# A change to a kernel

A Trainium2 kernel in raw Bass. Each change is traced through the code before it is run; then its result is given, and at the end why.

## The inputs

From the reference program:

~~~python
kernel_name = 'mk_flamingo_gated_d1_seqx_r4_f5b802'
~~~

The reference program's inputs, by name, type and shape:

~~~text
x: float32 [4, 512, 512]
ctx_512: float32 [4, 512, 128]
g_xattn: float32 [1]
g_ffn: float32 [1]
L0_xattn_Wq: float32 [128, 128]
L0_xattn_Wk: float32 [128, 128]
L0_xattn_gamma_raw: float32 []
L0_ffn_gate_w: float32 [8, 512]
L0_ffn_w1: float32 [8, 1024, 512]
L0_ffn_w2: float32 [8, 512, 1024]
L0_ffn_w3: float32 [8, 1024, 512]
~~~

## The kernel

This version passes the check below. Parts that the changes do not touch are left out, as marked.

~~~python
from contextlib import ExitStack
import concourse.bass as bass
from concourse import mybir
F32 = mybir.dt.float32
F32R = mybir.dt.float32r
BF16 = mybir.dt.bfloat16
F16 = mybir.dt.float16
I8 = mybir.dt.int8
I32 = mybir.dt.int32
U32 = mybir.dt.uint32
ALU = mybir.AluOpType
ACT = mybir.ActivationFunctionType
AX = mybir.AxisListType
P = 128
B, N, D = 4, 512, 512
TOKENS = B * N
TB = N // P
TILES = B * TB
HALF = TILES // 2
KTH = int(N * 0.3)
SIM_SCALE = 1.0 / (32.0 ** 0.5 * 4.0)
EPS = 1e-5
E, I = 8, 1024
DC = D // P
IC = I // P
COLS = 512
PAIR = 2 * TB
PICKS = 2 * PAIR
EARLY, WRITTEN = 1, 2
PER = TOKENS // P + EARLY
PLACES = E * PER
REGION = PER * P
META, TOKEN, SCALE, SHIFT = D, D + E, D + E + 1, D + E + 2
ROW = D + E + 3
GROUPS, OPS, OPW = 3, 4, 1024
SEARCH = 4
ON_VECTOR = 3
WINDOW = 8
AIM = KTH - (WINDOW + 1) / 2
NEWTON = 180.5
BIG = 3.0e38
WORK_END = 2064
SCRATCH = TB * N + 2 * N
WARM = 10
MOST_BLOCKS = 2 * TOKENS // P + E + WRITTEN
def build(nc, x, xT, ctxT, wq_rows, wk_rows, gateT, weights, gains, out):
    found = nc.dram_tensor("found", (P + TOKENS, ROW), F32).ap()
# ... lines 48 to 53 left out
    with stack:
        def sb(name, shape, dt=F32, on=stack):
            return on.enter_context(nc.sbuf_tensor(name, shape, dt))
        def sem(name):
            return stack.enter_context(nc.semaphore(name))
        raw = sb("raw", [P, GROUPS, OPS * OPW])
# ... lines 60 to 73 left out
        part1 = ExitStack()
        front = sb("front", [P, TILES * N + 4096 + WORK_END], F32, part1)
        S = front[:, 0:TILES * N].rearrange("p (t n) -> p t n", n=N)
        work = front[:, TILES * N:TILES * N + 4096 + WORK_END]
        xb = sb("xb", [P, B, TB, D], F32, part1)
        scratch = sb("scratch", [P, SCRATCH], F32, part1)
        wq = sb("wq", [P, P], F32, part1)
        wk = sb("wk", [P, P], F32, part1)
        gate_w = sb("gate_w", [P, DC, E], F32, part1)
        gate_c = sb("gate_c", [P, DC, E], F32, part1)
        row_sum = sb("row_sum", [P, TILES], F32, part1)
        minus_mean = sb("minus_mean", [P, B, TB], F32, part1)
        spread = sb("spread", [P, TILES], F32, part1)
        gap = sb("gap", [P, PAIR], F32, part1)
        upper = sb("upper", [P, P], BF16, part1)
        ones_b = sb("ones_b", [P, P], BF16, part1)
        ones_f = sb("ones_f", [P, 1], F32, part1)
        gain_in = sb("gain_in", [P, 3], F32, part1)
        gain = sb("gain", [P, 6], F32, part1)
        tanh_x, gamma, tanh_f, c1, c2, neg_c1 = (gain[:, k:k + 1] for k in range(6))
        small = sb("small", [P, 16], F32, part1)
        sim_mv = sb("sim_mv", [P, TILES, 2], F32, part1)
        sim_sd = sb("sim_sd", [P, TILES], F32, part1)
        half_pow = sb("half_pow", [P, TILES], F32, part1)
        rsqrt_pow = sb("rsqrt_pow", [P, TB], F32, part1)
        low = sb("low", [P, TILES, 2], F32, part1)
# ... lines 100 to 111 left out
        rank8 = sb("rank8", [P, TILES, 8], F32, part1)
        pick = sb("pick", [P, TILES, 8], F32, part1)
        thr = sb("thr", [P, TILES], F32, part1)
        settled = sb("settled", [P, 1], F32, part1)
        settled_i = sb("settled_i", [P, 1], I32, part1)
        max8 = sb("max8", [P, 8], F32, part1)
        ln_stats = sb("ln_stats", [P, TB, 6], F32, part1)
        ln_mv = sb("ln_mv", [P, B, TB, 2], F32, part1)
        ln_v = sb("ln_v", [P, 2, B, TB], F32, part1)
        ln_r = sb("ln_r", [P, 2, B, TB], F32, part1)
        ln_m = sb("ln_m", [P, 2, B, TB], F32, part1)
        ln_s = sb("ln_s", [P, B, TB], F32, part1)
        ln_o = sb("ln_o", [P, 2, B, TB], F32, part1)
        score, place = top8[:, 0:PAIR, :], top8[:, PAIR:2 * PAIR, :]
        best = sb("best", [P, PAIR, 8], F32, part1)
# ... lines 127 to 134 left out
        before = sb("before", [P, 3, E], BF16, part1)
# ... lines 136 to 161 left out
        xT_hi = sb("xT_hi", [P, DC, P], F32R)
        xT_lo = sb("xT_lo", [P, DC, P], F32R)
        act_g = sb("act_g", [P, 2, COLS])
        h = sb("h", [P, 2, COLS])
# ... lines 166 to 172 left out
        ctx_sb = work[:, 0:2048].rearrange("p (b n) -> p b n", b=B)
        base_score = wk[:, :].rearrange("p (t e) -> p t e", e=E)
        wqk = scratch[:, 0:P]
        ones = scratch[:, P:2 * P]
        sim_stats = scratch[:, 2 * P:2 * P + 6 * TILES].rearrange("p (b i s) -> p b i s", b=B, s=6)
        pad = scratch[:, 512:512 + ROW]
        xT_in_raw = [raw[:, 1, DC * N * k:DC * N * (k + 1)].rearrange("p (c n) -> p c n", c=DC) for k in range(2)]
        QT = [work[:, 2048 + N * k:2048 + N * (k + 1)] for k in range(2)]
        flags = [work[:, 3072 + 256 * k:3328 + 256 * k].bitcast(BF16) for k in range(ON_VECTOR)]
        signs = [work[:, 3840 + 128 * k:3968 + 128 * k].bitcast(I8) for k in range(2 * (HALF - ON_VECTOR))]
        IN_WORK = (4096 + WORK_END) // N
        masked = [work[:, N * k:N * (k + 1)] for k in range(IN_WORK)]
        masked += [scratch[:, N * k:N * (k + 1)] for k in range(TILES - IN_WORK)]
        below = [raw[:, 2, 128 * k:128 * (k + 1)].bitcast(I8) for k in range(TILES)]
        left_over = masked[TILES - 1]
        A = [work[:, 2048 * k:2048 * (k + 1)].rearrange("p (i n) -> p i n", i=TB) for k in range(2)]
        routing = [scratch, xb[:, 2:4, :, :].rearrange("p b i n -> p (b i n)")]
        SLOTS = PICKS * P // 2
        in_slot = [r[:, 0:SLOTS].bitcast(F16).rearrange("p (m s) -> p m s", s=P) for r in routing]
        in_column = [r[:, SLOTS:SLOTS + PICKS * PLACES // 2].bitcast(F16).rearrange("p (m c) -> p m c", m=PICKS) for r in routing]
# ... lines 193 to 196 left out
        token_i = meta[:, :, :, TOKEN - D].bitcast(I32)
        even = [S[:, TB * k:TB * (k + 1), :] for k in (0, 1, 2, 1)]
        bank = [stack.enter_context(nc.psum_tensor(f"bank{k}", [P, COLS], F32)) for k in range(8)]
        GATE, UP, Y_BANK, X_BANK = (0, 2), (1, 3), 7, 6
        H_BANK = (4, 5)
        X_FIRST = 0
        base_ps = bank[7][:, 256:256 + TILES * E].rearrange("p (t e) -> p t e", e=E)
        gate_ps = bank[6][:, 64:64 + E]
        settled_ps = bank[6][0:1, 64:65]
        scores_ps = [bank[k][:, 128:128 + PAIR * E].rearrange("p (i e) -> p i e", e=E) for k in (7, 5)]
        rank_ps = [bank[k][:, 0:PAIR * E].rearrange("p (i e) -> p i e", e=E) for k in (7, 5)]
        early_ps = bank[7][:, PAIR * E:PAIR * E + 1]
        total_ps = bank[5][:, PAIR * E:PAIR * E + E]
        early_row_ps = bank[7][:, 96:98]
        turned_ps = [bank[k][0:E, :] for k in (4, 6, 4, 6)]
        rows_ps = bank[6][:, 0:PLACES]
        wqk_in, gate_in, gain_in_s = sem("wqk_in"), sem("gate_in"), sem("gain_in_s")
        ctx_in = [sem(f"ctx_in{b}") for b in range(B)]
        x_in = [sem(f"x_in{b}") for b in range(B)]
        xT_in = [sem(f"xT_in{b}") for b in range(B)]
        raw_in = [sem(f"raw_in{q}") for q in range(GROUPS)]
        raw_in_0 = [sem(f"raw_in_0_{q}") for q in range(GROUPS)]
# ... lines 219 to 223 left out
        probe_set = [sem("probe_set0"), sem("probe_set1")]
        act_counted = [sem("act_counted0"), sem("act_counted1")]
        probe_final, masked_set = sem("probe_final"), sem("masked_set")
        top8_set, half_counted, all_counted = sem("top8_set"), sem("half_counted"), sem("all_counted")
        settled_set, settled_mm, thr_set = sem("settled_set"), sem("settled_mm"), sem("thr_set")
        gains_act, gains_set = sem("gains_act"), sem("gains_set")
        ln1_stats, base_set = sem("ln1_stats"), sem("base_set")
        ln1_set, ln2_set, pads_in, blank_in = sem("ln1_set"), sem("ln2_set"), sem("pads_in"), sem("blank_in")
        sig_set, A_set, AA_mm, x1_set = sem("sig_set"), sem("A_set"), sem("AA_mm"), sem("x1_set")
        x1_stored = [sem(f"x1_stored{b}") for b in range(B)]
        x1_found, meta_found = [sem(f"x1_found{b}") for b in range(B)], [sem(f"meta_found{q}") for q in range(2)]
        scores_mm, meta_set = sem("scores_mm"), sem("meta_set")
        turned_mm, turned_out = sem("turned_mm"), sem("turned_out")
        gate_sums, gate_set, base_mm, base_out, even_out = sem("gate_sums"), sem("gate_set"), sem("base_mm"), sem("base_out"), sem("even_out")
        ones_set, mean_set, spread_set = sem("ones_set"), sem("mean_set"), sem("spread_set")
        lead_set, share_set, mask_set, rank_mm = sem("lead_set"), sem("share_set"), sem("mask_set"), sem("rank_mm")
# ... lines 240 to 251 left out
        def entry(eng, row, e, least, most):
            return eng.value_load(table[0:1, bass.ds(e + row * E, 1)], min_val=least, max_val=most)
        def blocks(eng, e):
            first = entry(eng, 0, e, 0, MOST_BLOCKS - 1)
            end = entry(eng, 1, e, 1, MOST_BLOCKS)
            return eng.Fori(first, end)
        block = stack.enter_context(nc.Block())
        @block.sync
        def _(sp):
            sp.dma_start(wq[:, :], wq_rows).then_inc(wqk_in, 16)
            sp.dma_start(wk[:, :], wk_rows).then_inc(wqk_in, 16)
            for b in range(B):
                sp.dma_start(ctx_sb[:, b, :], ctxT[:, b, :]).then_inc(ctx_in[b], 16)
            sp.dma_start(gate_w[:, :, :], gateT).then_inc(gate_in, 16)
            for b in range(B):
                sp.dma_start(xb[:, b, :, :], x_tiles[b]).then_inc(x_in[b], 16)
            def load_xT(b):
                sp.dma_start(xT_in_raw[b % 2], xT[b]).then_inc(xT_in[b], 16)
            load_xT(0)
            load_xT(1)
            sp.dma_start(raw[:, 0, :], w_groups[0, 0]).then_inc(raw_in_0[0], 16)
            sp.wait_ge(consts, 1)
            sp.dma_start(found[P + PAIR * P:P + TOKENS, :].rearrange("(i p) d -> p i d", p=P),
                         pad.unsqueeze(1).to_broadcast([P, PAIR, ROW])).then_inc(blank_in, 16)
            for b in range(2, B):
                sp.wait_ge(base_mm, b - 1)
                load_xT(b)
            sp.wait_ge(base_mm, B)
            sp.dma_start(raw[:, 1, :], w_groups[0, 1]).then_inc(raw_in_0[1], 16)
            sp.wait_ge(all_counted, 1)
            sp.dma_start(raw[:, 2, :], w_groups[0, 2]).then_inc(raw_in_0[2], 16)
            def store_x1(b):
                sp.wait_ge(x1_set, TB * (b + 1))
                if b >= 2:
                    sp.wait_ge(blank_in, 16)
                sp.dma_start(found_x[b], xb[:, b, :, :]).then_inc(x1_found[b], 16)
                sp.dma_start(out_tiles[b], xb[:, b, :, :]).then_inc(x1_stored[b], 16)
            def store_meta(q):
                sp.wait_ge(meta_set, q + 1)
                sp.dma_start(found_meta[q], meta[:, 2 * q:2 * q + 2, :, :].rearrange("p b i n -> p (b i) n")).then_inc(meta_found[q], 16)
            store_x1(0)
            store_x1(1)
            store_meta(0)
            sp.wait_ge(xtile_in, 16)
            store_x1(2)
            store_x1(3)
            store_meta(1)
            def next_weights(e):
                for q in range(GROUPS):
                    next_weights_of(e, q)
            def next_weights_of(e, q):
                sp.wait_ge(lo_set[q], OPS * e + OPS)
                sp.dma_start(raw[:, q, :], w_groups[bass.ds(e + 1, 1), q, :, :].squeeze(0)).then_inc(raw_in[q], 16)
            sp.wait_ge(xtile_in, 32)
            next_weights_of(0, 0)
            next_weights_of(0, 1)
            sp.wait_ge(xtile_in, 48)
            next_weights_of(0, 2)
            with sp.Fori(1, E - 1) as e:
                next_weights(e)
        @block.gpsimd
        def _(pool):
            nc.gpsimd.memset(half_pow[:, :], 0.5)
            nc.gpsimd.memset(rsqrt_pow[:, :], -0.5)
            nc.gpsimd.memset(ident[:, :], 0.0)
            nc.gpsimd.memset(no_shift[:, :], 0)
            nc.gpsimd.memset(upper[:, :], 1.0)
            nc.gpsimd.memset(ones_b[:, :], 1.0)
            nc.gpsimd.memset(ones_f[:, :], 1.0)
            nc.gpsimd.memset(pad, 0.0)
            nc.gpsimd.memset(before[:, 0, :], 0.0)
            nc.gpsimd.memset(ones, 1.0).then_inc(ones_set, 1)
            nc.gpsimd.iota(rank8[:, :, :], [[0, TILES], [1, 8]], 1, 0, allow_small_or_imprecise_dtypes=True)
            nc.gpsimd.iota(expert_no[:, :], [[1, E]], 0, 0, allow_small_or_imprecise_dtypes=True)
            nc.gpsimd.iota(region_row[:, :, :], [[0, PAIR], [REGION, E]], 0, 0, allow_small_or_imprecise_dtypes=True)
            nc.gpsimd.iota(token_i, [[P, TILES]], 0, 1)
# ... lines 328 to 341 left out
            pool.drain()
            nc.gpsimd.memset(small[:, 0:1], 0.0).then_inc(consts, 1)
            pool.wait_ge(consts, 1)
            pool.dma_start(out[TOKENS:TOKENS + P, :], pad[:, 0:D]).then_inc(y_added, 16)
# ... lines 346 to 352 left out
            steps = [0]
            def then(instruction):
                steps[0] += 1
                instruction.then_inc(pool_step, 1)
                pool.wait_ge(pool_step, steps[0])
            def base_scales(b):
                pool.wait_ge(ln1_stats, b + 1)
                then(nc.gpsimd.tensor_scalar(ln_v[:, 0, b, :], ln_mv[:, b, :, 1], EPS, 1.0, ALU.add, ALU.mult))
                then(nc.gpsimd.tensor_tensor(ln_r[:, 0, b, :], ln_v[:, 0, b, :], rsqrt_pow[:, :], ALU.pow))
                then(nc.gpsimd.tensor_tensor(ln_m[:, 0, b, :], ln_r[:, 0, b, :], ln_mv[:, b, :, 0], ALU.mult))
                nc.gpsimd.tensor_scalar(ln_s[:, b, :], ln_r[:, 0, b, :], c1, 1.0, ALU.mult, ALU.add)
                nc.gpsimd.tensor_scalar(ln_o[:, 0, b, :], ln_m[:, 0, b, :], neg_c1, 1.0, ALU.mult, ALU.mult).then_inc(ln1_set, 1)
            def row_scales(b):
                pool.wait_ge(spread_set, b + 1)
                then(nc.gpsimd.tensor_scalar(ln_v[:, 1, b, :], spread[:, TB * b:TB * (b + 1)], 1.0 / D, EPS, ALU.mult, ALU.add))
                then(nc.gpsimd.tensor_tensor(meta[:, b, :, SCALE - D], ln_v[:, 1, b, :], rsqrt_pow[:, :], ALU.pow))
                nc.gpsimd.tensor_tensor(meta[:, b, :, SHIFT - D], meta[:, b, :, SCALE - D], minus_mean[:, b, :], ALU.mult).then_inc(ln2_set, 1)
            def columns_of(q, picks):
# ... lines 371 to 376 left out
            def gather(at):
                nc.gpsimd.indirect_dma_start(
                    xtile[:, :], None, found, bass.IndirectOffsetOnAxis(ap=at, axis=0),
                    bounds_check=P + TOKENS - 1, oob_is_err=True,
                ).then_inc(xtile_in, 16)
            pool.wait_ge(gains_set, 1)
            for b in range(B):
                base_scales(b)
                pool.drain()
                for i in range(TB):
                    nc.gpsimd.tensor_scalar(xb[:, b, i, :], xb[:, b, i, :], ln_s[:, b, i:i + 1],
                                            ln_o[:, 0, b, i:i + 1], ALU.mult, ALU.add).then_inc(base_set, 1)
            row_scales(0)
            row_scales(1)
# ... lines 391 to 415 left out
            def add_blocks(e):
                with blocks(pool, e) as g:
                    add_y(g)
# ... lines 419 to 435 left out
        def _(pe):
            pe.wait_ge(wqk_in, 32)
            nc.tensor.matmul(bank[7][:, 0:P], wq[:, :], wk[:, :], start=True, stop=True).then_inc(wqk_mm, 1)
            def project(b):
                pe.wait_ge(ctx_in[b], 16)
                nc.tensor.matmul(bank[4 + b % 2][:, :], wqk[:, :], ctx_sb[:, b, :], start=True, stop=True).then_inc(qk_mm, 1)
            pe.wait_ge(wqk_set, 1)
            project(0)
            project(1)
            for b in range(B):
                pe.wait_ge(qk_out, b + 1)
                for i in range(TB):
                    if b > 0:
                        pe.wait_ge(sim_out, TB * (b - 1) + i + 1)
                    nc.tensor.matmul(bank[i][:, :], QT[b % 2][:, i * P:(i + 1) * P], ctx_sb[:, b, :], start=True, stop=True).then_inc(sim_mm, 1)
                if b + 2 < B:
                    project(b + 2)
            pe.wait_ge(gate_in, 16)
            pe.wait_ge(ones_set, 1)
            for c in range(DC):
                last = nc.tensor.matmul(gate_ps, ones, gate_w[:, c, :], start=(c == 0), stop=(c == DC - 1))
            last.then_inc(gate_sums, 1)
            def base_scores(b):
                pe.wait_ge(xT_in[b], 16)
                for i in range(TB):
                    for c in range(DC):
                        last = nc.tensor.matmul(base_ps[:, TB * b + i, :], xT_in_raw[b % 2][:, c, i * P:(i + 1) * P], gate_c[:, c, :],
                                                start=(c == 0), stop=(c == DC - 1))
                last.then_inc(base_mm, 1)
            pe.wait_ge(consts, 1)
            pe.wait_ge(gate_set, 1)
            for b in range(B):
                base_scores(b)
            pe.wait_ge(settled_set, 1)
            nc.tensor.matmul(settled_ps, ones_f[:, :], settled[:, :], start=True, stop=True).then_inc(settled_mm, 1)
            for _ in range(WARM):
                nc.tensor.matmul(bank[5][:, 0:P], ident[:, :], ident[:, :], start=True, stop=True)
            def add_transposed(b, tiles):
                At = A[b % 2]
                pe.wait_ge(A_set, b + 1)
                for i in tiles:
                    if b > 0:
                        pe.wait_ge(even_out, TB * (b - 1) + i + 1)
                    for j in range(TB):
                        nc.tensor.matmul(bank[i][:, j * P:(j + 1) * P], At[:, j, i * P:(i + 1) * P],
                                         ident[:, :], start=(j == 0), stop=False, is_transpose=True)
                    nc.tensor.matmul(bank[i][:, :], ident[:, :], At[:, i, :], start=False, stop=True).then_inc(AA_mm, 1)
            def even_scores(b):
                pe.wait_ge(even_out, TB * (b + 1))
                if b >= 2:
                    pe.wait_ge(turned_out, b - 1)
                for c in range(DC):
                    last = nc.tensor.matmul(turned_ps[b], gate_c[:, c, :], even[b][:, c, :], start=(c == 0), stop=(c == DC - 1))
                last.then_inc(turned_mm, 1)
            def turn_scores(b):
                pe.wait_ge(turned_out, b + 1)
                pe.wait_ge(base_out, 1)
                for i in range(TB):
                    last = nc.tensor.transpose(scores_ps[b // 2][:, b % 2 * TB + i, :], turned[b][:, i * P:(i + 1) * P], ident[0:E, 0:E])
                last.then_inc(scores_mm, 1)
            def ranks(q):
                pe.wait_ge(mask_set, q + 1)
                nc.tensor.matmul(rank_ps[q], upper[:, :], mask[:, :, :], start=True, stop=False)
                for j in range(PAIR - 1):
                    nc.tensor.matmul(rank_ps[q][:, j + 1:, :], ones_b[:, :], mask[:, j:j + 1, :].to_broadcast([P, PAIR - 1 - j, E]),
                                     start=False, stop=False)
                nc.tensor.matmul(rank_ps[q], ones_b[:, :], before[:, q:q + 1, :].to_broadcast([P, PAIR, E]), start=False, stop=True)
                if q == 0:
                    last = nc.tensor.matmul(early_ps, ones_b[:, :], before[:, 1, 0:1], start=True, stop=True)
# ... lines 505 to 521 left out
            def three(out_ap, hi, lo, hi_w, lo_w, start, stop):
                nc.tensor.matmul(out_ap, hi, hi_w, start=start, stop=False)
                nc.tensor.matmul(out_ap, lo, hi_w, start=False, stop=False)
                return nc.tensor.matmul(out_ap, hi, lo_w, start=False, stop=stop)
            def transpose_x(n, into=X_BANK):
                pe.wait_ge(xn_set, n)
                for c in range(DC):
                    last = nc.tensor.transpose(bank[into][:, c * P:(c + 1) * P], xtile[:, c * P:(c + 1) * P], ident[:, :])
                last.then_inc(xT_mm, 1)
# ... lines 531 to 538 left out
            def transpose_h(s):
                for c in range(DC):
                    last = nc.tensor.transpose(bank[H_BANK[s]][:, c * P:(c + 1) * P], h[:, s, c * P:(c + 1) * P], ident[:, :])
                last.then_inc(hT_mm[s], 1)
# ... lines 543 to 650 left out
        def _(act):
# ... lines 652 to 655 left out
            nc.scalar.activation(gamma, gain_in[:, 1:2], ACT.Sigmoid)
            nc.scalar.activation(tanh_f, gain_in[:, 2:3], ACT.Tanh).then_inc(gains_act, 1)
            act.wait_ge(wqk_mm, 1)
            nc.scalar.activation(wqk[:, :], bank[7][:, 0:P], ACT.Copy).then_inc(wqk_set, 1)
            def projected(b):
                act.wait_ge(qk_mm, b + 1)
                if b >= 2:
                    act.wait_ge(sim_mm, TB * (b - 1))
                nc.scalar.activation(QT[b % 2], bank[4 + b % 2][:, :], ACT.Copy).then_inc(qk_out, 1)
            def similar(b):
                for i in range(TB):
                    act.wait_ge(sim_mm, b * TB + i + 1)
                    nc.scalar.activation(S[:, b * TB + i, :], bank[i][:, :], ACT.Copy).then_inc(sim_out, 1)
# ... lines 669 to 688 left out
            def count_masked(t):
                return nc.scalar.activation(below[t], masked[t], ACT.Sign, bias=small[:, 6:7], scale=1.0,
                                            accum_out=act_sum[:, t:t + 1])
            def split_high(q, steps):
                for j in steps:
                    nc.scalar.activation(w_hi[q][:, j, :], raw[:, q, j * OPW:(j + 1) * OPW], ACT.Copy).then_inc(hi_set[q], 1)
            def sigmoids(b):
                if b >= 2:
                    act.wait_ge(AA_mm, TB * (b - 1))
                act.wait_ge(top8_set, TILES // 2)
                nc.scalar.activation(A[b % 2], S[:, b * TB:(b + 1) * TB, :], ACT.Sigmoid, scale=SIM_SCALE).then_inc(sig_set, 1)
            def even_rows(b, tiles=range(TB)):
                if b == 3:
                    act.wait_ge(turned_mm, 2)
                    act.wait_ge(x1_set, 2 * TB)
                for i in tiles:
                    act.wait_ge(AA_mm, TB * b + i + 1)
                    nc.scalar.activation(even[b][:, i, :], bank[i][:, :], ACT.Copy, scale=c2).then_inc(even_out, 1)
            def spreads(b):
                act.wait_ge(mean_set, b + 1)
                if b % 2 == 1:
                    act.wait_ge(spread_set, b)
                for i in range(TB):
                    t = TB * b + i
                    last = nc.scalar.activation(squares[b // 2][:, i, :], xb[:, b, i, :], ACT.Square, bias=minus_mean[:, b, i:i + 1],
                                                scale=1.0, accum_out=spread[:, t:t + 1])
                last.then_inc(spread_set, 1)
            def shares(q):
                act.wait_ge(lead_set, q + 1)
                nc.scalar.activation(share[:, :, :], lead[:, :, :], ACT.Sigmoid).then_inc(share_set, 1)
            def normal_x(n):
                act.wait_ge(xtile_in, n * 16)
                nc.scalar.activation(xtile[:, 0:D], xtile[:, 0:D], ACT.Identity, bias=xtile[:, SHIFT:SHIFT + 1],
                                     scale=xtile[:, SCALE:SCALE + 1]).then_inc(xn_set, 1)
            def x_high(n, of=X_BANK):
                act.wait_ge(xT_mm, n)
                nc.scalar.activation(xT_hi[:, :, :], bank[of][:, :].rearrange("p (c n) -> p c n", c=DC), ACT.Copy).then_inc(xhi_set, 1)
            act.wait_ge(probe_final, 1)
            for t in range(TILES):
                if t == 3 * TB:
                    act.wait_ge(half_counted, 1)
                    sigmoids(0)
                    sigmoids(1)
                act.wait_ge(masked_set, t + 1)
                last = count_masked(t)
                if t == TILES // 2 - 1:
                    last.then_inc(half_counted, 1)
            last.then_inc(all_counted, 1)
            def turned_scores(b):
                act.wait_ge(turned_mm, b + 1)
                nc.scalar.activation(turned[b], turned_ps[b], ACT.Copy).then_inc(turned_out, 1)
            even_rows(0)
            sigmoids(2)
            even_rows(1)
            sigmoids(3)
            turned_scores(0)
            spreads(0)
# ... lines 746 to 764 left out
            def silu(s, nth):
                act.wait_ge(gate_mm[s], nth)
                nc.scalar.activation(act_g[:, s, :], bank[GATE[s]][:, :], ACT.Silu).then_inc(silu_set[s], 1)
            def h_high(s, nth):
                act.wait_ge(hT_mm[s], nth)
                nc.scalar.activation(hT_hi[:, s, :], bank[H_BANK[s]][:, :], ACT.Copy).then_inc(hhi_set[s], 1)
# ... lines 771 to 779 left out
            def fresh_high(q, j, done):
                act.wait_ge(piece_done[q], done[j])
                split_high(q, [j])
# ... lines 783 to 813 left out
                        x_high(nth + 1)
                        h_high(1, nth)
                    act.nop()
        @block.vector
        def _(dve):
            V = nc.vector
            def row_moments(b, tiles):
                for i in tiles:
                    V.bn_stats(ln_stats[:, i, :], xb[:, b, i, :])
            def aggregate(b):
                dve.drain()
                for i in range(TB):
                    last = V.bn_aggr(ln_mv[:, b, i, :], ln_stats[:, i, :])
                last.then_inc(ln1_stats, 1)
                dve.drain()
            def x_stats(b):
                dve.wait_ge(x_in[b], 16)
                row_moments(b, range(TB))
                aggregate(b)
            def sim_rows(b):
                for i in range(TB):
                    dve.wait_ge(sim_out, TB * b + i + 1)
                    V.bn_stats(sim_stats[:, b, i, :], S[:, TB * b + i, :])
            def sim_spread(half):
                dve.drain()
                for t in range(half * HALF, (half + 1) * HALF):
                    last = V.bn_aggr(sim_mv[:, t, :], sim_stats[:, t // TB, t % TB, :])
                last.then_inc(sim_moments, 1)
            V.memset(low[:, :, 1], 296.6)
            V.memset(high[:, :, 1], 58.9)
            def first_probes(half):
                ts = slice(half * HALF, (half + 1) * HALF)
                dve.wait_ge(sd_set, half + 1)
                V.scalar_tensor_tensor(probe[0][:, ts, 0], sim_sd[:, ts], 0.5, sim_mv[:, ts, 0], ALU.mult, ALU.add).then_inc(probe_set[half], 1)
                V.scalar_tensor_tensor(low[:, ts, 0], sim_sd[:, ts], -0.2, sim_mv[:, ts, 0], ALU.mult, ALU.add)
                V.scalar_tensor_tensor(high[:, ts, 0], sim_sd[:, ts], 1.2, sim_mv[:, ts, 0], ALU.mult, ALU.add)
                V.tensor_scalar(slope[:, ts], sim_sd[:, ts], 1.0 / NEWTON, None, ALU.mult)
                dve.drain()
            def flag(half, k):
                for n in range(ON_VECTOR):
                    t = half * HALF + n
                    V.tensor_scalar(flags[n], S[:, t, :], probe[k % 2][:, t, 0:1], None, ALU.is_ge, ALU.add,
                                    accum_out=probe[k % 2][:, t, 1:2])
            def all_counts(half, k):
                dve.wait_ge(act_counted[half], k + 1)
                at = slice(half * HALF + ON_VECTOR, (half + 1) * HALF)
                V.tensor_scalar(probe[k % 2][:, at, 1], act_sum[:, at], -0.5, N / 2.0, ALU.mult, ALU.add)
                dve.drain()
# ... lines 862 to 871 left out
            def second_probes(half):
                ts = slice(half * HALF, (half + 1) * HALF)
                all_counts(half, 0)
                V.scalar_tensor_tensor(frac[:, :], probe[0][:, ts, 1], -AIM, slope[:, ts], ALU.add, ALU.mult)
                dve.drain()
                V.tensor_tensor(probe[1][:, ts, 0], probe[0][:, ts, 0], frac[:, :], ALU.add).then_inc(probe_set[half], 1)
                tighten(half, 0)
            def next_probes(half, k):
                ts = slice(half * HALF, (half + 1) * HALF)
                all_counts(half, k)
                tighten(half, k)
                V.tensor_tensor(span[:, :, :], low[:, ts, :], high[:, ts, :], ALU.subtract)
                dve.drain()
                V.reciprocal(inv[:, :], span[:, :, 1])
                dve.drain()
                V.scalar_tensor_tensor(frac[:, :], low[:, ts, 1], -AIM, inv[:, :], ALU.add, ALU.mult)
                dve.drain()
                V.scalar_tensor_tensor(frac[:, :], frac[:, :], 0.95, span[:, :, 0], ALU.min, ALU.mult)
                dve.drain()
                V.tensor_tensor(probe[(k + 1) % 2][:, ts, 0], low[:, ts, 0], frac[:, :], ALU.subtract).then_inc(probe_set[half], 1)
                dve.drain()
            dve.wait_ge(gains_act, 1)
            V.tensor_tensor(small[:, 1:2], tanh_x, gamma, ALU.mult)
            dve.drain()
            V.tensor_tensor(c1, tanh_x, small[:, 1:2], ALU.subtract)
            V.tensor_scalar(c2, small[:, 1:2], 0.5, None, ALU.mult)
            dve.drain()
            V.tensor_scalar(neg_c1, c1, -1.0, None, ALU.mult).then_inc(gains_set, 1)
            sim_rows(0)
            sim_rows(1)
            sim_spread(0)
            dve.wait_ge(x_in[0], 16)
            row_moments(0, range(2))
            first_probes(0)
            sim_rows(2)
            flag(0, 0)
            sim_rows(3)
            sim_spread(1)
            row_moments(0, range(2, TB))
            aggregate(0)
            first_probes(1)
            second_probes(0)
            flag(1, 0)
            second_probes(1)
            x_stats(1)
            dve.wait_ge(gate_sums, 1)
            V.scalar_tensor_tensor(gate_c[:, :, :], gate_ps.unsqueeze(1).to_broadcast([P, DC, E]), -1.0 / D,
                                   gate_w[:, :, :], ALU.mult, ALU.add).then_inc(gate_set, 1)
            for k in range(1, SEARCH):
                for half in range(2):
                    flag(half, k)
                    next_probes(half, k)
                    if k == 1:
                        x_stats(2 + half)
            V.tensor_scalar(in_window[:, :], high[:, :, 1], float(KTH - WINDOW), None, ALU.is_ge)
            dve.drain()
            last_probe = probe[SEARCH % 2]
            V.copy_predicated(last_probe[:, :, 0], in_window[:, :], high[:, :, 0])
            dve.drain()
            V.memset(small[:, 6:7], BIG / 4).then_inc(probe_final, 1)
            dve.drain()
            for pair in range(TILES // 4):
                tiles = range(pair * 4, pair * 4 + 4)
                if pair == IN_WORK // 4:
                    dve.wait_ge(y_added, 16)
                    dve.wait_ge(pads_in, 16)
                    dve.wait_ge(blank_in, 16)
                for t in tiles:
                    V.tensor_scalar(masked[t], S[:, t, :], last_probe[:, t, 0:1], -BIG, ALU.is_ge, ALU.mult)
                dve.drain()
                for t in tiles:
                    V.tensor_tensor(masked[t], masked[t], S[:, t, :], ALU.add).then_inc(masked_set, 1)
                dve.drain()
                for t in tiles:
                    V.max(top8[:, t, :], masked[t]).then_inc(top8_set, 1)
            dve.wait_ge(base_mm, B)
            dve.wait_ge(ln1_set, B)
            V.tensor_tensor(base_score[:, :, :], base_ps, ln_s[:, :, :].rearrange("p b i -> p (b i)").unsqueeze(2).to_broadcast([P, TILES, E]),
                            ALU.mult).then_inc(base_out, 1)
            dve.wait_ge(all_counted, 1)
            V.tensor_scalar(count[:, :], act_sum[:, :], 0.5, float(KTH) - N / 2.0, ALU.mult, ALU.add)
            dve.drain()
            V.tensor_tensor(pick[:, :, :], rank8[:, :, :], count[:, :].unsqueeze(2).to_broadcast([P, TILES, 8]), ALU.is_equal)
            dve.drain()
            V.tensor_reduce(settled[:, :], pick[:, :, :], AX.XY, ALU.add).then_inc(settled_set, 1)
# ... lines 957 to 978 left out
            with dve.Else():
                dve.nop()
            V.memset(small[:, 3:4], 0.0).then_inc(thr_set, 1)
            dve.drain()
            def mask_A(b):
                dve.wait_ge(sig_set, b + 1)
                for i in range(TB):
                    t = b * TB + i
                    last = V.scalar_tensor_tensor(A[b % 2][:, i, :], S[:, t, :], thr[:, t:t + 1], A[b % 2][:, i, :],
                                                  ALU.is_ge, ALU.mult)
                last.then_inc(A_set, 1)
            def x1(b):
                for i in range(TB):
                    t = TB * b + i
                    dve.wait_ge(even_out, t + 1)
                    V.scalar_tensor_tensor(xb[:, b, i, :], even[b][:, i, :], 1.0, xb[:, b, i, :],
                                           ALU.mult, ALU.add, accum_out=row_sum[:, t:t + 1]).then_inc(x1_set, 1)
                dve.drain()
                V.tensor_scalar(minus_mean[:, b, :], row_sum[:, TB * b:TB * (b + 1)], -1.0 / D, None, ALU.mult).then_inc(mean_set, 1)
            def split_low(q, done, steps):
                for j in steps:
                    dve.wait_ge(hi_set[q], done * OPS + j + 1)
                    V.tensor_tensor(w_lo[q][:, j, :], raw[:, q, j * OPW:(j + 1) * OPW], w_hi[q][:, j, :].bitcast(F32),
                                    ALU.subtract).then_inc(lo_set[q], 1)
            def first_low(q, steps):
                dve.wait_ge(hi_in[q], 16)
                dve.wait_ge(raw_in_0[q], 16)
                if q == 1:
                    for b in range(2):
                        dve.wait_ge(x1_found[b], 16)
                        dve.wait_ge(x1_stored[b], 16)
                for j in steps:
                    V.tensor_tensor(w_lo[q][:, j, :], raw[:, q, j * OPW:(j + 1) * OPW], w_hi[q][:, j, :].bitcast(F32),
                                    ALU.subtract).then_inc(lo_set[q], 1)
            def choose(q):
                dve.wait_ge(scores_mm, 2 * q + 2)
                V.tensor_tensor(score[:, :, :], scores_ps[q], base_score[:, PAIR * q:PAIR * (q + 1), :], ALU.add)
                dve.drain()
                for i in range(PAIR):
                    V.max(best[:, i, :], score[:, i, :])
                dve.drain()
                for i in range(PAIR):
                    V.max_index(best_at[:, i, :], best[:, i, :], score[:, i, :])
                V.tensor_tensor(gap[:, :], best[:, :, 0], best[:, :, 1], ALU.subtract)
                dve.drain()
                V.tensor_copy(best_f[:, :, :], best_at[:, :, 0:2])
                dve.drain()
                V.tensor_tensor(chosen[:, :, :, :], expert_no[:, :].unsqueeze(1).unsqueeze(1).to_broadcast([P, PAIR, 2, E]), best_f[:, :, :].unsqueeze(3).to_broadcast([P, PAIR, 2, E]), ALU.is_equal)
                dve.drain()
                V.tensor_tensor(mask[:, :, :], chosen[:, :, 0, :], chosen[:, :, 1, :], ALU.add)
                V.tensor_reduce(mask_sum[:, :], chosen[:, :, :, :].rearrange("p i k e -> p e (i k)"), AX.X, ALU.add)
                dve.drain()
                V.tensor_tensor(before[:, q + 1, :], before[:, q, :], mask_sum[:, :], ALU.add).then_inc(mask_set, 1)
            def leads(q):
                dve.wait_ge(ln2_set, 2 * q + 2)
                scale = meta[:, 2 * q:2 * q + 2, :, SCALE - D]
                gaps = gap[:, :].rearrange("p (b i) -> p b i", b=2)
                for k, sign in enumerate((1.0, -1.0)):
                    last = V.scalar_tensor_tensor(lead[:, :, k].rearrange("p (b i) -> p b i", b=2), gaps, sign, scale, ALU.mult, ALU.mult)
                last.then_inc(lead_set, 1)
# ... lines 1039 to 1074 left out
            def early_places():
                V.scalar_tensor_tensor(early_slot[:, :], place[:, :, 0], 1.0, mask[:, :, 0], ALU.add, ALU.mult)
                dve.drain()
# ... lines 1078 to 1132 left out
            def place_columns(experts):
                for e in experts:
                    at = 0 if e == 0 else entry(dve, 0, e, 1, MOST_BLOCKS - 1)
                    V.tensor_copy(rows_at[:, bass.ds(at, PER)], region_rows_at[:, e * PER:(e + 1) * PER])
                    dve.drain()
            def next_rows(n):
                return V.tensor_scalar(rows_now[:, :], zero[:, :], rows_at[:, bass.ds(n, 1)], None, ALU.add)
# ... lines 1140 to 1147 left out
            def take_meta():
                dve.drain()
                V.tensor_copy(meta_now[:, :], meta_next[:, :])
                V.tensor_copy(token_now[:, :], token_next[:, :])
                dve.drain()
            def product(s, nth, ups):
                dve.wait_ge(silu_set[s], nth)
                dve.wait_ge(piece_done[s], ups)
                V.tensor_tensor(h[:, s, :], bank[UP[s]][:, :], act_g[:, s, :], ALU.mult).then_inc(h_set[s], 1)
            def h_low(s, nth):
                dve.wait_ge(hhi_set[s], nth)
                V.tensor_tensor(hT_lo[:, s, :], bank[H_BANK[s]][:, :], hT_hi[:, s, :].bitcast(F32), ALU.subtract).then_inc(hT_set[s], 1)
            def scale_y(e, g, ups):
                dve.wait_ge(piece_done[2], ups)
                dve.wait_ge(y_added, g * 16 + 16)
                V.tensor_scalar(y[:, :], bank[Y_BANK][:, :], meta_now[:, bass.ds(e, 1)], None, ALU.mult).then_inc(y_out, 1)
                V.tensor_copy(token_out[:, :], token_now[:, :]).then_inc(y_set, 1)
            mask_A(0)
            mask_A(1)
            x1(0)
            mask_A(2)
            x1(1)
            mask_A(3)
            first_low(0, range(2))
            choose(0)
            leads(0)
            first_low(0, [2])
            places(0)
            early_places()
            early_slots(0)
# ... lines 1178 to 1186 left out
            take_meta()
            V.memset(small[:, 5:6], 0.0).then_inc(y_out, 1)
            first_low(1, [1])
            pad_early()
# ... lines 1191 to 1253 left out
def kernel(x, ctx_512, g_xattn, g_ffn, L0_xattn_Wq, L0_xattn_Wk, L0_xattn_gamma_raw, L0_ffn_gate_w,
# ... lines 1255 to 1258 left out
    def plain(a):
        return np.ascontiguousarray(np.asarray(a))
# ... lines 1261 to 1274 left out
    aps = [nc.dram_tensor(k, a.shape, mybir.dt.from_np(a.dtype), kind="ExternalInput").ap() for k, a in arrays.items()]
    out = nc.dram_tensor("out", (TOKENS + P, D), F32, kind="ExternalOutput").ap()
# ... lines 1277 to 1280 left out
~~~

## The check

Each version is built for the chip and then run in the instruction-level simulator with its race detector on. The run must end, and the outputs must be finite and agree with the reference within bounds. A version can fail by a data race, a semaphore race, a deadlock, NaN or inf, wrong values, a read of memory that it has not written, or a refusal by the build. The simulator fills memory that was never written with NaN and refuses most reads of bytes that still belong to an earlier tile.

## Change 1, to the kernel above

~~~diff
--- before.py
+++ after.py
@@ -80,7 +80,7 @@
         wq = sb("wq", [P, P], F32, part1)
         wk = sb("wk", [P, P], F32, part1)
         gate_w = sb("gate_w", [P, DC, E], F32, part1)
-        gate_c = sb("gate_c", [P, DC, E], F32, part1)
+        gate_c = sb("gate_c", [P, DC, E + 1], F32, part1)
         row_sum = sb("row_sum", [P, TILES], F32, part1)
         minus_mean = sb("minus_mean", [P, B, TB], F32, part1)
         spread = sb("spread", [P, TILES], F32, part1)
@@ -89,8 +89,8 @@
         ones_b = sb("ones_b", [P, P], BF16, part1)
         ones_f = sb("ones_f", [P, 1], F32, part1)
         gain_in = sb("gain_in", [P, 3], F32, part1)
-        gain = sb("gain", [P, 6], F32, part1)
-        tanh_x, gamma, tanh_f, c1, c2, neg_c1 = (gain[:, k:k + 1] for k in range(6))
+        gain = sb("gain", [P, 5], F32, part1)
+        tanh_x, gamma, tanh_f, c1, c2 = (gain[:, k:k + 1] for k in range(5))
         small = sb("small", [P, 16], F32, part1)
         sim_mv = sb("sim_mv", [P, TILES, 2], F32, part1)
         sim_sd = sb("sim_sd", [P, TILES], F32, part1)
@@ -115,8 +115,8 @@
         settled = sb("settled", [P, 1], F32, part1)
         settled_i = sb("settled_i", [P, 1], I32, part1)
         max8 = sb("max8", [P, 8], F32, part1)
-        ln_stats = sb("ln_stats", [P, TB, 6], F32, part1)
-        ln_mv = sb("ln_mv", [P, B, TB, 2], F32, part1)
+        minus_mean_x = sb("minus_mean_x", [P, TILES], F32, part1)
+        spread_x = sb("spread_x", [P, TILES], F32, part1)
         ln_v = sb("ln_v", [P, 2, B, TB], F32, part1)
         ln_r = sb("ln_r", [P, 2, B, TB], F32, part1)
         ln_m = sb("ln_m", [P, 2, B, TB], F32, part1)
@@ -176,13 +176,14 @@
         ones = scratch[:, P:2 * P]
         sim_stats = scratch[:, 2 * P:2 * P + 6 * TILES].rearrange("p (b i s) -> p b i s", b=B, s=6)
         pad = scratch[:, 512:512 + ROW]
-        xT_in_raw = [raw[:, 1, DC * N * k:DC * N * (k + 1)].rearrange("p (c n) -> p c n", c=DC) for k in range(2)]
+        xT_in_raw = [raw[:, 1 + k // 2, DC * N * (k % 2):DC * N * (k % 2 + 1)].rearrange("p (c n) -> p c n", c=DC) for k in range(B)]
         QT = [work[:, 2048 + N * k:2048 + N * (k + 1)] for k in range(2)]
         flags = [work[:, 3072 + 256 * k:3328 + 256 * k].bitcast(BF16) for k in range(ON_VECTOR)]
         signs = [work[:, 3840 + 128 * k:3968 + 128 * k].bitcast(I8) for k in range(2 * (HALF - ON_VECTOR))]
         IN_WORK = (4096 + WORK_END) // N
         masked = [work[:, N * k:N * (k + 1)] for k in range(IN_WORK)]
         masked += [scratch[:, N * k:N * (k + 1)] for k in range(TILES - IN_WORK)]
+        squares_x = raw[:, 2, TILES * P:TILES * P + TB * N].rearrange("p (i n) -> p i n", n=N)
         below = [raw[:, 2, 128 * k:128 * (k + 1)].bitcast(I8) for k in range(TILES)]
         left_over = masked[TILES - 1]
         A = [work[:, 2048 * k:2048 * (k + 1)].rearrange("p (i n) -> p i n", i=TB) for k in range(2)]
@@ -200,7 +201,7 @@
         GATE, UP, Y_BANK, X_BANK = (0, 2), (1, 3), 7, 6
         H_BANK = (4, 5)
         X_FIRST = 0
-        base_ps = bank[7][:, 256:256 + TILES * E].rearrange("p (t e) -> p t e", e=E)
+        base_ps = bank[7][:, 256:256 + TILES * (E + 1)].rearrange("p (t e) -> p t e", e=E + 1)
         gate_ps = bank[6][:, 64:64 + E]
         settled_ps = bank[6][0:1, 64:65]
         scores_ps = [bank[k][:, 128:128 + PAIR * E].rearrange("p (i e) -> p i e", e=E) for k in (7, 5)]
@@ -227,7 +228,7 @@
         top8_set, half_counted, all_counted = sem("top8_set"), sem("half_counted"), sem("all_counted")
         settled_set, settled_mm, thr_set = sem("settled_set"), sem("settled_mm"), sem("thr_set")
         gains_act, gains_set = sem("gains_act"), sem("gains_set")
-        ln1_stats, base_set = sem("ln1_stats"), sem("base_set")
+        mean_x_set, spread_x_set, base_set = sem("mean_x_set"), sem("spread_x_set"), sem("base_set")
         ln1_set, ln2_set, pads_in, blank_in = sem("ln1_set"), sem("ln2_set"), sem("pads_in"), sem("blank_in")
         sig_set, A_set, AA_mm, x1_set = sem("sig_set"), sem("A_set"), sem("AA_mm"), sem("x1_set")
         x1_stored = [sem(f"x1_stored{b}") for b in range(B)]
@@ -264,21 +265,17 @@
                 sp.dma_start(ctx_sb[:, b, :], ctxT[:, b, :]).then_inc(ctx_in[b], 16)
             sp.dma_start(gate_w[:, :, :], gateT).then_inc(gate_in, 16)
             for b in range(B):
+                sp.dma_start(xT_in_raw[b], xT[b]).then_inc(xT_in[b], 16)
+            for b in range(B):
                 sp.dma_start(xb[:, b, :, :], x_tiles[b]).then_inc(x_in[b], 16)
-            def load_xT(b):
-                sp.dma_start(xT_in_raw[b % 2], xT[b]).then_inc(xT_in[b], 16)
-            load_xT(0)
-            load_xT(1)
             sp.dma_start(raw[:, 0, :], w_groups[0, 0]).then_inc(raw_in_0[0], 16)
             sp.wait_ge(consts, 1)
             sp.dma_start(found[P + PAIR * P:P + TOKENS, :].rearrange("(i p) d -> p i d", p=P),
                          pad.unsqueeze(1).to_broadcast([P, PAIR, ROW])).then_inc(blank_in, 16)
-            for b in range(2, B):
-                sp.wait_ge(base_mm, b - 1)
-                load_xT(b)
             sp.wait_ge(base_mm, B)
             sp.dma_start(raw[:, 1, :], w_groups[0, 1]).then_inc(raw_in_0[1], 16)
             sp.wait_ge(all_counted, 1)
+            sp.wait_ge(spread_x_set, B)
             sp.dma_start(raw[:, 2, :], w_groups[0, 2]).then_inc(raw_in_0[2], 16)
             def store_x1(b):
                 sp.wait_ge(x1_set, TB * (b + 1))
@@ -318,6 +315,7 @@
             nc.gpsimd.memset(upper[:, :], 1.0)
             nc.gpsimd.memset(ones_b[:, :], 1.0)
             nc.gpsimd.memset(ones_f[:, :], 1.0)
+            nc.gpsimd.memset(gate_c[:, :, E], 1.0)
             nc.gpsimd.memset(pad, 0.0)
             nc.gpsimd.memset(before[:, 0, :], 0.0)
             nc.gpsimd.memset(ones, 1.0).then_inc(ones_set, 1)
@@ -356,12 +354,12 @@
                 instruction.then_inc(pool_step, 1)
                 pool.wait_ge(pool_step, steps[0])
             def base_scales(b):
-                pool.wait_ge(ln1_stats, b + 1)
-                then(nc.gpsimd.tensor_scalar(ln_v[:, 0, b, :], ln_mv[:, b, :, 1], EPS, 1.0, ALU.add, ALU.mult))
+                pool.wait_ge(spread_x_set, b + 1)
+                then(nc.gpsimd.tensor_scalar(ln_v[:, 0, b, :], spread_x[:, TB * b:TB * (b + 1)], 1.0 / D, EPS, ALU.mult, ALU.add))
                 then(nc.gpsimd.tensor_tensor(ln_r[:, 0, b, :], ln_v[:, 0, b, :], rsqrt_pow[:, :], ALU.pow))
-                then(nc.gpsimd.tensor_tensor(ln_m[:, 0, b, :], ln_r[:, 0, b, :], ln_mv[:, b, :, 0], ALU.mult))
+                then(nc.gpsimd.tensor_tensor(ln_m[:, 0, b, :], ln_r[:, 0, b, :], minus_mean_x[:, TB * b:TB * (b + 1)], ALU.mult))
                 nc.gpsimd.tensor_scalar(ln_s[:, b, :], ln_r[:, 0, b, :], c1, 1.0, ALU.mult, ALU.add)
-                nc.gpsimd.tensor_scalar(ln_o[:, 0, b, :], ln_m[:, 0, b, :], neg_c1, 1.0, ALU.mult, ALU.mult).then_inc(ln1_set, 1)
+                nc.gpsimd.tensor_scalar(ln_o[:, 0, b, :], ln_m[:, 0, b, :], c1, 1.0, ALU.mult, ALU.mult).then_inc(ln1_set, 1)
             def row_scales(b):
                 pool.wait_ge(spread_set, b + 1)
                 then(nc.gpsimd.tensor_scalar(ln_v[:, 1, b, :], spread[:, TB * b:TB * (b + 1)], 1.0 / D, EPS, ALU.mult, ALU.add))
@@ -459,7 +457,7 @@
                 pe.wait_ge(xT_in[b], 16)
                 for i in range(TB):
                     for c in range(DC):
-                        last = nc.tensor.matmul(base_ps[:, TB * b + i, :], xT_in_raw[b % 2][:, c, i * P:(i + 1) * P], gate_c[:, c, :],
+                        last = nc.tensor.matmul(base_ps[:, TB * b + i, :], xT_in_raw[b][:, c, i * P:(i + 1) * P], gate_c[:, c, :],
                                                 start=(c == 0), stop=(c == DC - 1))
                 last.then_inc(base_mm, 1)
             pe.wait_ge(consts, 1)
@@ -485,7 +483,7 @@
                 if b >= 2:
                     pe.wait_ge(turned_out, b - 1)
                 for c in range(DC):
-                    last = nc.tensor.matmul(turned_ps[b], gate_c[:, c, :], even[b][:, c, :], start=(c == 0), stop=(c == DC - 1))
+                    last = nc.tensor.matmul(turned_ps[b], gate_c[:, c, 0:E], even[b][:, c, :], start=(c == 0), stop=(c == DC - 1))
                 last.then_inc(turned_mm, 1)
             def turn_scores(b):
                 pe.wait_ge(turned_out, b + 1)
@@ -723,17 +721,31 @@
             def x_high(n, of=X_BANK):
                 act.wait_ge(xT_mm, n)
                 nc.scalar.activation(xT_hi[:, :, :], bank[of][:, :].rearrange("p (c n) -> p c n", c=DC), ACT.Copy).then_inc(xhi_set, 1)
+            def spreads_x(b):
+                act.wait_ge(x_in[b], 16)
+                if b > 0:
+                    act.wait_ge(spread_x_set, b)
+                for i in range(TB):
+                    t = TB * b + i
+                    last = nc.scalar.activation(squares_x[:, i, :], xb[:, b, i, :], ACT.Square, bias=minus_mean_x[:, t:t + 1],
+                                                scale=1.0, accum_out=spread_x[:, t:t + 1])
+                last.then_inc(spread_x_set, 1)
+            act.wait_ge(mean_x_set, 1)
+            spreads_x(0)
             act.wait_ge(probe_final, 1)
             for t in range(TILES):
+                if t == TB or t == 2 * TB:
+                    spreads_x(t // TB)
                 if t == 3 * TB:
                     act.wait_ge(half_counted, 1)
                     sigmoids(0)
-                    sigmoids(1)
                 act.wait_ge(masked_set, t + 1)
                 last = count_masked(t)
                 if t == TILES // 2 - 1:
                     last.then_inc(half_counted, 1)
             last.then_inc(all_counted, 1)
+            sigmoids(1)
+            spreads_x(3)
             def turned_scores(b):
                 act.wait_ge(turned_mm, b + 1)
                 nc.scalar.activation(turned[b], turned_ps[b], ACT.Copy).then_inc(turned_out, 1)
@@ -817,19 +829,6 @@
         @block.vector
         def _(dve):
             V = nc.vector
-            def row_moments(b, tiles):
-                for i in tiles:
-                    V.bn_stats(ln_stats[:, i, :], xb[:, b, i, :])
-            def aggregate(b):
-                dve.drain()
-                for i in range(TB):
-                    last = V.bn_aggr(ln_mv[:, b, i, :], ln_stats[:, i, :])
-                last.then_inc(ln1_stats, 1)
-                dve.drain()
-            def x_stats(b):
-                dve.wait_ge(x_in[b], 16)
-                row_moments(b, range(TB))
-                aggregate(b)
             def sim_rows(b):
                 for i in range(TB):
                     dve.wait_ge(sim_out, TB * b + i + 1)
@@ -894,35 +893,29 @@
             V.tensor_tensor(small[:, 1:2], tanh_x, gamma, ALU.mult)
             dve.drain()
             V.tensor_tensor(c1, tanh_x, small[:, 1:2], ALU.subtract)
-            V.tensor_scalar(c2, small[:, 1:2], 0.5, None, ALU.mult)
+            V.tensor_scalar(c2, small[:, 1:2], 0.5, None, ALU.mult).then_inc(gains_set, 1)
             dve.drain()
-            V.tensor_scalar(neg_c1, c1, -1.0, None, ALU.mult).then_inc(gains_set, 1)
             sim_rows(0)
             sim_rows(1)
             sim_spread(0)
-            dve.wait_ge(x_in[0], 16)
-            row_moments(0, range(2))
             first_probes(0)
             sim_rows(2)
             flag(0, 0)
             sim_rows(3)
             sim_spread(1)
-            row_moments(0, range(2, TB))
-            aggregate(0)
             first_probes(1)
+            dve.wait_ge(gate_sums, 1)
+            V.scalar_tensor_tensor(gate_c[:, :, 0:E], gate_ps.unsqueeze(1).to_broadcast([P, DC, E]), -1.0 / D,
+                                   gate_w[:, :, :], ALU.mult, ALU.add).then_inc(gate_set, 1)
             second_probes(0)
             flag(1, 0)
             second_probes(1)
-            x_stats(1)
-            dve.wait_ge(gate_sums, 1)
-            V.scalar_tensor_tensor(gate_c[:, :, :], gate_ps.unsqueeze(1).to_broadcast([P, DC, E]), -1.0 / D,
-                                   gate_w[:, :, :], ALU.mult, ALU.add).then_inc(gate_set, 1)
             for k in range(1, SEARCH):
                 for half in range(2):
                     flag(half, k)
                     next_probes(half, k)
-                    if k == 1:
-                        x_stats(2 + half)
+            dve.wait_ge(base_mm, B)
+            V.tensor_scalar(minus_mean_x[:, :], base_ps[:, :, E], -1.0 / D, None, ALU.mult).then_inc(mean_x_set, 1)
             V.tensor_scalar(in_window[:, :], high[:, :, 1], float(KTH - WINDOW), None, ALU.is_ge)
             dve.drain()
             last_probe = probe[SEARCH % 2]
@@ -944,10 +937,6 @@
                 dve.drain()
                 for t in tiles:
                     V.max(top8[:, t, :], masked[t]).then_inc(top8_set, 1)
-            dve.wait_ge(base_mm, B)
-            dve.wait_ge(ln1_set, B)
-            V.tensor_tensor(base_score[:, :, :], base_ps, ln_s[:, :, :].rearrange("p b i -> p (b i)").unsqueeze(2).to_broadcast([P, TILES, E]),
-                            ALU.mult).then_inc(base_out, 1)
             dve.wait_ge(all_counted, 1)
             V.tensor_scalar(count[:, :], act_sum[:, :], 0.5, float(KTH) - N / 2.0, ALU.mult, ALU.add)
             dve.drain()
@@ -987,6 +976,10 @@
                     last = V.scalar_tensor_tensor(A[b % 2][:, i, :], S[:, t, :], thr[:, t:t + 1], A[b % 2][:, i, :],
                                                   ALU.is_ge, ALU.mult)
                 last.then_inc(A_set, 1)
+            def base_scores():
+                dve.wait_ge(ln1_set, B)
+                V.tensor_tensor(base_score[:, :, :], base_ps[:, :, 0:E], ln_s[:, :, :].rearrange("p b i -> p (b i)").unsqueeze(2).to_broadcast([P, TILES, E]),
+                                ALU.mult).then_inc(base_out, 1)
             def x1(b):
                 for i in range(TB):
                     t = TB * b + i
@@ -1168,6 +1161,7 @@
             mask_A(2)
             x1(1)
             mask_A(3)
+            base_scores()
             first_low(0, range(2))
             choose(0)
             leads(0)
~~~

### Trace

**Step 1. Inventory.**
- `gate_c` grows to [128,4,9]. `gain` shrinks to 5 columns and `neg_c1` goes. `minus_mean_x` and `spread_x` replace `ln_stats` and `ln_mv`.
- `xT_in_raw` becomes four views in `raw[:,1]` and `raw[:,2]`. `squares_x` is new in `raw[:,2]`.
- `base_ps` in bank 7 gets 9 columns per tile. `ln1_stats` becomes `mean_x_set` and `spread_x_set`.
- SP loads all of `xT` without waits, and the `raw[:,2]` weight load also waits for `spread_x_set`.
- Pool sets `gate_c[:,:,E]` to 1.0, and `base_scales` uses the new sums.
- PE uses the new views, and `gate_c[:,c,0:E]` in `even_scores`.
- ACT gains `spreads_x`, and `sigmoids(1)` moves after the counting.
- DVE loses the moments. It gains `minus_mean_x`, `gate_c` earlier, and `base_scores()` after `mask_A(3)`. The old block with `wait_ge(ln1_set, B)` leaves its place after the `V.max` loop.

**Step 2. Space and banks.** Per partition, 24+32+1 floats are removed and 4+16+16 are added, so the footprint falls. `base_ps` covers columns 256 to 256+16*9=400 of 512. Scores (128..191), ranks (0..63) and early cells (64, 96..97) stay clear.

**Step 3. Is the ninth column written before it is read?** Pool writes `gate_c[:, :, E]` before the `ones` memset that raises `ones_set`, and before `pool.drain()` and `consts`. PE waits for `consts` 1, then `gate_set` 1. DVE fills columns 0..7 after `gate_sums`. Each matmul has a 128x128 stationary operand and a 128x9 moving one. For t=0 it writes 256..264, for t=7 319..327, for t=15 391..399. Groups are closed one after another, so a later `start` clears bits that no open group needs. The Trainium skill's PSUM page says that `first_mm` clears bits, not data. All operands are legal.

**Step 4. The raw views.** The views are raw1[0:2048], raw1[2048:4096], raw2[0:2048] and raw2[2048:4096]. `below` takes raw2[0:2048], and `squares_x` takes raw2[2048:4096]. Could ACT overwrite `xT` while PE reads it? `spreads_x(0)` waits for `mean_x_set`, which DVE raises after `dve.wait_ge(base_mm, B)`. `probe_final` comes later still. The weight load of raw1 waits for `base_mm` 4, and that of raw2 also for `all_counted` and `spread_x_set` 4. These lines close it.

**Step 5. Arithmetic.** Column E holds sum(x), so `minus_mean_x` is -mean. `Square` with that bias accumulates the squared deviations. Pool forms sum/512+EPS, the power -0.5, then r*(-mean)*c1, equal to the old `neg_c1` product. `gains_set` now sits on the `c2` instruction. `c1` precedes it on DVE, a strict FIFO, so its completion covers `c1`. The values agree.

**Step 6. Can ACT, Pool and DVE block each other?** DVE reaches `mean_x_set` without needing `spreads_x`. ACT runs b=0 before the counts, b=1 at t=4, b=2 at t=8 and b=3 after t=15. `sigmoids(0)` at t=12 has `half_counted` 1 from t=7, and `top8_set` 8 comes from DVE. `sigmoids(1)` overwrites masked[4..7], already counted and reduced. Then `spread_x_set` reaches 4, Pool reaches `ln1_set` 4, and `base_scores()` can finish. PE's `turn_scores` waits for `base_out`, but it also needs `turned_out` 1, which ACT gives after `sigmoids(3)`. `mask_A(3)` needs only `sig_set` 4. No cycle appears. The exact PE call order is left out.

**Step 7. Bank 7 while `base_ps` is read.** The first read follows `base_mm` 4. PE then waits for `settled_set`, raised later by DVE. The second read comes before `base_out`, on which `turn_scores` waits. Its work between these two waits uses banks 0..6. No printed pair meets in bank 7.

**Step 8. Which wait went away with the moved block?** Pool rewrites each `xb[:, b, i, :]` in place and raises `base_set`. `x1(b)` on DVE reads and writes those bytes, and its only wait is `dve.wait_ge(even_out, t + 1)`. Formerly DVE passed `ln1_set` 4 before `x1(0)`. That fourth increment comes from `base_scales(3)`, later in Pool order than the scaling of xb[0], xb[1] and xb[2]; on Pool, `then` waits and `pool.drain()` stand between. The wait therefore ordered `x1(0)` and `x1(1)` after Pool's writes. `leads(0)`, with `ln2_set` 2, stands before the later `x1` calls and covers xb[3] in the same way.

**Step 9. What orders `x1(0)` now?** The calls are `mask_A(0)`, `mask_A(1)`, `x1(0)`, `mask_A(2)`, `x1(1)`, `mask_A(3)`, `base_scores()`. The `ln1_set` wait comes last. For t=0, `even_out` 1 comes from ACT after `AA_mm` 1, PE after `A_set` 1, DVE after `sig_set` 1. No link in that chain waits for Pool's scaling. For t=7, `even_out` 8 is the same. `spread_x_set` runs from ACT to Pool, the wrong direction.

ACT's `spreads_x(3)` orders ACT's own read and waits only for `x_in[3]` and `spread_x_set` 3, neither of which follows Pool's write. At t=0 Pool will usually be finished in time, but no semaphore says so. Tile xb[1] is in the same position.

**Step 10. Could another line close it?** `y_added`, `pads_in` and `blank_in` concern early DMAs. No printed line waits for `base_set`. The stretch of DVE between `settled_set` and `dve.Else()` and the PE calls are left out. A `base_set` wait there would close this, and it is not guessed at. The printed waits for `ln1_set` and `ln2_set` were enough to order the earlier version without one.

**Step 11. Weighing.** Layout, values, banks and progress hold. The single fault found is the in-place write of xb[0] and xb[1] by Pool against the read and write by `x1`, once `ln1_set` is waited for after them. It rests on no hidden `base_set` wait. The forecast is a data race in SBUF at `x1(0)`.

Verdict before the run: it fails with a data race (chance of passing: 37 in 100).

### Result

The version failed with a data race.

~~~text
RaceCondition: Single-core race (core 0)
READ(xb) without proper synchronization with prior op WRITE(xb) which is Pool instruction #44, but this READ is only synchronized with Pool instructions through #36.
Prior Instruction I-186 :  PL TensorScalarPtr out=[dt.float32@xb_set:[[8192, 128], [1, 512]]] in=[dt.float32@xb_set:[[8192, 128], [1, 512]], dt.float32@ln_s_set:[[16, 128], [1, 1]], dt.float32@ln_o_set:[[32, 128], [1, 1]]] op0=AluOpType.mult reverse0=False op1=AluOpType.add reverse1=False apply_transpose=False is_tensor_scalar_addr=False is_scalar_tensor_tensor=False is_tensor_tensor_scan=False negate_second_output=False  update:S[base_set]++1
Current Instruction I-1915 : DVE TensorScalarPtr wait:S[even_out]>=1 out=[dt.float32@xb_set:[[8192, 128], [1, 512]], dt.float32@row_sum_set:[[16, 128], [1, 1]]] in=[dt.float32@front_set:[[14352, 128], [1, 512]], 1, dt.float32@xb_set:[[8192, 128], [1, 512]]] op0=AluOpType.mult reverse0=False op1=AluOpType.add reverse1=False apply_transpose=False is_tensor_scalar_addr=False is_scalar_tensor_tensor=True is_tensor_tensor_scan=False negate_second_output=False  update:S[x1_set]++1
~~~

## Trying a fix

Steps 8 and 9 found this: Pool #44 (I-186) scales `xb`, DVE I-1915 is the first `x1(0)` read, and its `even_out>=1` leaves Pool known only through #36. `x1` must wait for `base_set` itself, which also covers xb[1] and keeps `base_scores()` late.

~~~diff
--- before.py
+++ after.py
@@ -982,4 +982,5 @@
                                 ALU.mult).then_inc(base_out, 1)
             def x1(b):
+                dve.wait_ge(base_set, TB * (b + 1))
                 for i in range(TB):
                     t = TB * b + i
~~~

Pool raises `base_set` once per scaled tile, so `TB * (b + 1)` counts every write of batches 0 to b; later increments follow the `then` waits and drain of `base_scales(b + 1)`. Pool needs `spread_x_set` 1 and 2 here, which ACT gives during its counts, before any `x1`, so no cycle appears. No space changes. Remaining risk: another ordering that the moved `ln1_set` wait used to give, or a conflict in left-out lines. Chance of passing: 83 in 100.

The patched version passed the check.

The run confirms that the wait closes the reported race, in the check and not on a chip. It cures the fault and covers all four batches. It is coarser than needed: the first tile of a batch also waits for the other three, so that overlap is given up. "`x1` must wait for `base_set`" is too strong, since an earlier `ln1_set` wait would also order these reads. `spread_x_set` 1 comes before the counts: `spreads_x(0)` stands above `act.wait_ge(probe_final, 1)`.

## Why change 1 failed

The rule comes from the message: a read needs a synchronised path from the prior write on another engine. Before the change, the `ln1_set` wait ahead of `x1(0)` gave that path without naming it.

The Trainium skill's architecture page calls unsynchronised access by independent engines a real hazard. If Pool lags on a chip, `x1` is formed from unscaled values or is overwritten.

The trace in hindsight. The forecast before the first run was right. Steps 8 and 9 decided it. The recounts hold: 57 floats removed against 36 added, `base_ps` ending at column 400, and `even_out` 8 for t=7.

The calls of `x1(2)` and `x1(3)` are not printed, but the printed lines bear out step 8's placing of `leads(0)` before them: their `even_out` waits need `mask_A(2)` and `mask_A(3)`, and neither call stands in the printed lines from `mask_A(2)` to `leads(0)`. Step 9's "Pool will usually be finished in time" is a guess. The failing run settles step 10's doubt: no hidden `base_set` wait ordered `x1(0)`. It does not single out xb[1], though in the patched version the wait in `x1` covers every batch.

To carry over. When a wait is moved later on an engine's queue together with the block that it served, check each instruction that it used to precede against the work that the signal follows. Where one of the two writes a buffer that the other reads or writes, here `xb`, find what still orders them.
